# A change to a kernel

A Trainium2 kernel in Tile for eight cores. Each change is traced through the code before it is run; then its result is given, and at the end why.

## The inputs

From the reference program:

~~~python
kernel_name = 'mk_xattn_ffn_d1_seqx_r8_cacaa6'
~~~

The reference program's inputs, by name, type and shape, before any split over the cores:

~~~text
x: bfloat16 [128, 64, 128]
ctx_1024: bfloat16 [128, 64, 128]
L0_xattn_w: bfloat16 [1, 1, 128]
L0_xattn_u: bfloat16 [1, 1, 128]
L0_ffn_Ws1: bfloat16 [128, 512]
L0_ffn_bs1: bfloat16 [512]
L0_ffn_Ws2: bfloat16 [256, 128]
L0_ffn_bs2: bfloat16 [128]
L0_ffn_We1: bfloat16 [12, 128, 768]
L0_ffn_be1: bfloat16 [12, 768]
L0_ffn_We2: bfloat16 [12, 384, 128]
L0_ffn_be2: bfloat16 [12, 128]
L0_ffn_Wr: bfloat16 [128, 12]
L0_ffn_br: bfloat16 [12]
~~~

## The kernel

This version passes the check below.

~~~python
import concourse.tile as tile
from concourse import mybir, bass
from concourse.libnrt import PhysicalAddress, logical_to_physical_core_id
from concourse.replica_groups import get_dma_mask_from_physical
dt = mybir.dt
AF = mybir.ActivationFunctionType
OP = mybir.AluOpType
AX = mybir.AxisListType
F32, BF, FH = dt.float32, dt.bfloat16, dt.float16
E, CAP, TAU, LAST = 12, 256, 1.5, 2
def input_shard_spec():
    s = ("core_a", "core_b", "hbm")
    return {"x": (s, None, None), "ctx_1024": (s, None, None)}
def kernel(tc, ins, outs):
    nc = tc.nc
    V, A, T, G = nc.vector, nc.scalar, nc.tensor, nc.gpsimd
    out = outs[0]
    with (
        tc.tile_pool(name="sb", bufs=1) as sb,
        tc.tile_pool(name="wk", bufs=2) as wk,
        tc.tile_pool(name="pacc", bufs=1, space=bass.MemoryType.PSUM) as pacc,
        tc.tile_pool(name="ps", bufs=6, space=bass.MemoryType.PSUM) as ps,
    ):
        def bank(shape, dtype=F32):
            return ps.tile(shape, dtype, name="bk", tag="bk")
        c_sb = [sb.tile([128, 4, 128], BF, name="c_sb%d" % h) for h in range(2)]
        x_sb = [sb.tile([128, 4, 128], BF, name="x_sb%d" % h) for h in range(2)]
        tokv = lambda t: t.rearrange("b t d -> (b t) d").rearrange("(h p k) d -> h p k d", h=2, k=4)
        wu = sb.tile([128, 2], BF, name="wu")
        nc.scalar.dma_start(c_sb[1][:], tokv(ins["ctx_1024"])[1])
        A.preload_act_table_set("natural_log_exp_and_others")
        nc.sync.dma_start(c_sb[0][:], tokv(ins["ctx_1024"])[0])
        nc.sync.dma_start(wu[:, 0:1], ins["L0_xattn_w"].rearrange("a b c -> c (a b)"))
        nc.sync.dma_start(x_sb[0][:], tokv(ins["x"])[0])
        nc.sync.dma_start(wu[:, 1:2], ins["L0_xattn_u"].rearrange("a b c -> c (a b)"))
        nc.sync.dma_start(x_sb[1][:], tokv(ins["x"])[1])
        wr = sb.tile([128, E], BF, name="wr")
        nc.sync.dma_start(wr[:], ins["L0_ffn_Wr"][:])
        brow = sb.tile([128, 12], BF, name="brow")
        V.memset(brow[:], 0.0)
        nc.sync.dma_start(brow[0:1, :], ins["L0_ffn_br"][:].unsqueeze(0))
        ws1 = sb.tile([128, 512], BF, name="ws1")
        nc.sync.dma_start(ws1[:], ins["L0_ffn_Ws1"][:])
        ws2 = sb.tile([128, 2, 128], BF, name="ws2")
        nc.sync.dma_start(ws2[:], ins["L0_ffn_Ws2"].rearrange("(p c) d -> p c d", c=2))
        bs1 = sb.tile([128, 2, 2], BF, name="bs1")
        nc.sync.dma_start(bs1[:], ins["L0_ffn_bs1"].rearrange("(a p c) -> p a c", a=2, c=2))
        be1 = sb.tile([E, 768], BF, name="be1")
        nc.sync.dma_start(be1[:], ins["L0_ffn_be1"][:])
        b2 = sb.tile([13, 128], BF, name="b2")
        nc.sync.dma_start(b2[0:12, :], ins["L0_ffn_be2"][:])
        nc.sync.dma_start(b2[12:13, :], ins["L0_ffn_bs2"][:].unsqueeze(0))
        w1 = sb.tile([128, E, 768], BF, name="w1")
        w2 = sb.tile([128, E, 3, 128], BF, name="w2")
        for q in range(4):
            s = slice(3 * q, 3 * q + 3)
            nc.sync.dma_start(w1[:, s, :], ins["L0_ffn_We1"][s].rearrange("e d h -> d e h"))
            nc.sync.dma_start(w2[:, s], ins["L0_ffn_We2"][s].rearrange("e (p c) d -> p e c d", c=3))
        ones = sb.tile([128, 128], BF, name="ones")
        ident = sb.tile([128, 128], BF, name="ident")
        V.memset(ones[:], 1.0)
        G.affine_select(ident[:], ones[:], [[1, 128]], OP.is_equal, 0.0, base=0, channel_multiplier=-1)
        W = sb.tile([128, 9, 128], BF, name="W")
        G.tensor_copy(W[:, 3, :], ident[:])
        G.tensor_copy(W[:, 5, :], ident[:])
        onf = sb.tile([128, 256], F32, name="onf")
        V.memset(onf[:], 1.0)
        eps = sb.tile([128, 1], F32, name="eps")
        V.memset(eps[:], 1e-5)
        neg = sb.tile([128, 1], F32, name="neg")
        V.memset(neg[:], -1.0)
        idx = sb.tile([128, 208], dt.uint16, name="idx")
        V.memset(idx[:, 192:208], 0)
        c128 = sb.tile([128, 1], F32, name="c128")
        V.memset(c128[:], 128.0)
        U = sb.tile([128, 128], BF, name="U")
        G.affine_select(U[:], ones[:], [[1, 128]], OP.is_gt, 0.0, base=0, channel_multiplier=-1)
        Wd = sb.tile([128, 8, 13], BF, name="Wd")
        V.memset(Wd[:, :, 12:13], 1.0)
        io12 = sb.tile([128, E], F32, name="io12")
        G.iota(io12[:], [[1, E]], base=0, channel_multiplier=0, allow_small_or_imprecise_dtypes=True)
        vals = [sb.tile([128, 2, 8], FH, name="vals%d" % h) for h in range(2)]
        for h in range(2):
            G.iota(vals[h][:, 0, :], [[128, 4], [0, 2]], base=1 + 512 * h, channel_multiplier=1, allow_small_or_imprecise_dtypes=True)
        PE, ACT, DVE, POOL = mybir.EngineType.PE, mybir.EngineType.Activation, mybir.EngineType.DVE, mybir.EngineType.Pool
        io256 = sb.tile([128, 256, 8], FH, name="io256")
        R = sb.tile([128, 8, 8, 16], FH, name="R")
        iof = sb.tile([128, 640], FH, name="iof")
        flg = sb.tile([128, 2, 4, 2], BF, name="flg")
        late = sb.tile([1, 1], dt.int32, name="late")
        bsc = sb.tile([128, 2, 2], F32, name="bsc")
        def moreconst():
            G.iota(io256[:], [[1, 256], [0, 8]], base=0, channel_multiplier=0, allow_small_or_imprecise_dtypes=True)
            G.tensor_copy(R[:], ident[:].rearrange("p (m q) -> p m q", m=8).unsqueeze(2).to_broadcast([128, 8, 8, 16]))
            G.iota(iof[:], [[1, 640]], base=0, channel_multiplier=0, allow_small_or_imprecise_dtypes=True)
            G.tensor_copy(bsc[:], bs1[:])
        with tc.manual_schedule(engines={PE, ACT, DVE, POOL}):
            warm = bank([128, 512])
            ewp = sb.tile([128, 5], F32, name="ewp")
            dk = sb.tile([128, 256], F32, name="dk")
            acc = [pacc.tile([128, 4, 128], F32, name="acc%d" % h) for h in range(2)]
            S = [sb.tile([128, 4, 2, 128], BF, name="S%d" % h) for h in range(2)]
            FF = [sb.tile([128, 258], BF, name="FF%d" % h) for h in range(2)]
            GG = [sb.tile([128, 258], BF, name="GG%d" % h) for h in range(2)]
            xT = [sb.tile([128, 4, 128], BF, name="xT%d" % h) for h in range(2)]
            xTa = sb.tile([128, 8, 128], BF, name="xTa")
            t = {}
            def tl(name, h, shape, dtype=F32):
                t[name, h] = sb.tile(shape, dtype, name="%s_%d" % (name, h))
                return t[name, h]
            def turn(h):
                t["cT", h] = bank([128, 4, 128], BF)
                for b in range(4):
                    T.transpose(t["cT", h][:, b, :], c_sb[h][:, b, :], ident[:])
            def addx(h):
                T.matmul(acc[h][:], ident[:], x_sb[h][:], start=True, stop=False, skip_group_check=True)
            def ek(h):
                A.activation(S[h][:, :, 0, :], t["cT", h][:], AF.Exp)
            def pv(h):
                V.tensor_tensor(S[h][:, :, 1, :], t["cT", h][:], S[h][:, :, 0, :], OP.mult)
            def zs(h):
                z = t["z", h] = bank([128, 2, 256])
                for d in range(2):
                    for i in range(4):
                        b = 3 - i if d == 0 else i
                        T.matmul(z[:, d, :], W[:, b if d == 0 else 3 - b, :], S[h][:, b, :, :], start=(i == 0), stop=(i == 3))
            def scan(h):
                z = t["z", h]
                V.tensor_tensor_scan(FF[h][:, 1:257], dk[:], z[:, 0, :], 0.0, OP.mult, OP.add)
                V.tensor_tensor_scan(GG[h][:, 255::-1], dk[:], z[:, 1, ::-1], 0.0, OP.mult, OP.add)
                V.memset(FF[h][:, 0:256:16], 0.0)
            def edge(h):
                V.memset(GG[h][:, 16:258:16], 0.0)
            def stat(h, tag, src, bs):
                if ("st" + tag, h) not in t:
                    tl("st" + tag, h, [128, 4, 6])
                    tl("mv" + tag, h, [128, 4, 2])
                for b in bs:
                    V.bn_stats(t["st" + tag, h][:, b, :], src(b))
            def aggr(h, tag):
                for b in range(4):
                    V.bn_aggr(t["mv" + tag, h][:, b, :], t["st" + tag, h][:, b, :])
            def stats1(h, bs=range(4)):
                stat(h, "1", lambda b: x_sb[h][:, b, :], bs)
            def stats2(h, bs=range(4)):
                stat(h, "2", lambda b: t["xb", h][b // 2][:, b % 2, :], bs)
            def rstd(h, tag):
                rs = tl("rs" + tag, h, [128, 4])
                A.activation(rs[:], t["mv" + tag, h][:, :, 1], AF.Ln, bias=eps[:])
                A.activation(rs[:], rs[:], AF.Exp, scale=-0.5)
            def er(h):
                rs, mv = t["rs1", h], t["mv1", h]
                rn, mr = tl("rn", h, [128, 4]), tl("mr", h, [128, 4])
                tl("er", h, [128, 4, 128])
                G.tensor_scalar(rn[:], rs[:], -1.0, None, OP.mult)
                G.tensor_tensor(mr[:], mv[:, :, 0], rs[:], OP.mult)
            def er2(h, bs=range(4)):
                for b in bs:
                    A.activation(t["er", h][:, b, :], x_sb[h][:, b, :], AF.Exp, bias=t["mr", h][:, b:b + 1], scale=t["rn", h][:, b:b + 1])
            def loc(h, s):
                o = t["o%d" % s, h] = bank([128, 4, 128])
                for m in range(4):
                    T.matmul(o[:], S[h][:, m, s, :], W[:, 4 - m:8 - m, :], start=(m == 0), stop=False)
            def car(h, s):
                o = t["o%d" % s, h]
                T.matmul(o[:], FF[h][:, 128 * s:128 * s + 128], W[:, 5:9, :], start=False, stop=False)
                T.matmul(o[:], GG[h][:, 1 + 128 * s:129 + 128 * s], W[:, 0:4, :], start=False, stop=True)
            def den(h, bs=slice(0, 4)):
                if ("d2", h) not in t:
                    tl("d2", h, [128, 4, 128])
                    tl("res", h, [128, 4, 128], BF)
                V.scalar_tensor_tensor(t["d2", h][:, bs], t["er", h][:, bs], 1.0, t["o0", h][:, bs], OP.add, OP.mult)
            def inv(h, bs=slice(0, 4)):
                d2 = t["d2", h]
                A.activation(d2[:, bs], d2[:, bs], AF.Ln)
                A.activation(d2[:, bs], d2[:, bs], AF.Exp, scale=-1.0)
            def res(h, bs=slice(0, 4)):
                V.tensor_tensor(t["res", h][:, bs], t["o1", h][:, bs], t["d2", h][:, bs], OP.mult)
            hi, lo = slice(2, 4), slice(0, 2)
            def addx2(h):
                xb = t["xb", h] = [bank([128, 2, 128]), bank([128, 2, 128])]
                for i, bs in ((1, hi), (0, lo)):
                    T.matmul(xb[i][:], ident[:], x_sb[h][:, bs, :], start=True, stop=False)
            def add(h, bs):
                T.matmul(t["xb", h][bs.start // 2][:], ident[:], t["res", h][:, bs, :], start=False, stop=True)
            def addr(h):
                T.matmul(acc[h][:], ident[:], t["res", h][:], start=False, stop=False, skip_group_check=True)
            def shift(h):
                V.scalar_tensor_tensor(tl("nm", h, [128, 4])[:], t["mv2", h][:, :, 0], -1.0, t["rs2", h][:], OP.mult, OP.mult)
            def apply(h, eng, bs):
                rs, xb, nm = t["rs2", h], t["xb", h], t["nm", h]
                if ("xf", h) not in t:
                    tl("xf", h, [128, 4, 128], BF)
                    t["xp", h] = bank([128, 4, 128], BF)
                for b in bs:
                    xf, rb, nb = t["xf", h][:, b, :], rs[:, b:b + 1], nm[:, b:b + 1]
                    if eng is A:
                        A.activation(xf, xb[b // 2][:, b % 2, :], AF.Identity, bias=nb, scale=rb)
                    else:
                        V.tensor_scalar(xf, xb[b // 2][:, b % 2, :], rb, nb, OP.mult, OP.add)
            def turn2(h):
                for b in (2, 3, 0, 1):
                    T.transpose(t["xp", h][:, b, :], t["xf", h][:, b, :], ident[:])
            def evac(h):
                V.tensor_copy(xT[h][:], t["xp", h][:])
                G.tensor_copy(xTa[:, 4 * h:4 * h + 4, :], xT[h][:])
            def logit(h):
                lp = t["lp", h]
                for b in range(4):
                    T.matmul(lp[:, b, :], xT[h][:, b, :], wr[:], start=False, stop=(b == 3))
            def prelogit(h):
                t["lpb", h] = bank([128, 512])
                lp = t["lp", h] = t["lpb", h][:, 0:48].rearrange("p (b e) -> p b e", b=4)
                T.matmul(lp, ones[:], brow[:].unsqueeze(1).to_broadcast([128, 4, E]), start=True, stop=False)
            def top(h, bs=range(4)):
                if 0 in bs:
                    tl("m8", h, [128, 4, 8])
                for b in bs:
                    V.max(t["m8", h][:, b, :], t["lp", h][:, b, :])
            def where(h):
                mi = tl("mi", h, [128, 4, 8], dt.uint32)
                for b in range(4):
                    V.max_index(mi[:, b, :], t["m8", h][:, b, :], t["lp", h][:, b, :])
            def onehot(h):
                oh = tl("oh", h, [128, 4, 2, E], BF)
                V.tensor_tensor(oh[:], io12[:].unsqueeze(1).unsqueeze(1).to_broadcast([128, 4, 2, E]), t["mi", h][:, :, 0:2].unsqueeze(3).to_broadcast([128, 4, 2, E]), OP.is_equal)
            def mark(h):
                oh = t["oh", h]
                V.tensor_tensor(tl("mk", h, [128, 4, E], BF)[:], oh[:, :, 0], oh[:, :, 1], OP.add)
            def weights(h):
                m8 = t["m8", h]
                ed = tl("ed", h, [128, 4])
                G.tensor_tensor(ed[:], m8[:, :, 0], m8[:, :, 1], OP.subtract)
                A.activation(ed[:], ed[:], AF.Tanh, scale=0.5 / TAU)
                G.tensor_scalar(vals[h][:, 1, 0::2], ed[:], 0.5, 0.5, OP.mult, OP.add)
                G.tensor_scalar(vals[h][:, 1, 1::2], ed[:], -0.5, 0.5, OP.mult, OP.add)
            def precum():
                c1 = t["cum1"] = bank([128, 512])
                cum = t["cum", 1] = c1[:, 0:60].rearrange("p (b e) -> p b e", b=5)
                for b in range(4):
                    T.matmul(cum, ones[:], t["mk", 0][:, b:b + 1, :].to_broadcast([128, 5, E]), start=(b == 0), stop=False)
            def cumul(h):
                mk = t["mk", h]
                if h == 0:
                    t["cum", 0] = c0[:, 0:60].rearrange("p (b e) -> p b e", b=5)
                cum = t["cum", h]
                T.matmul(cum[:, 0:4, :], U[:], mk[:], start=(h == 0), stop=False)
                for k in (2, 1, 0):
                    n = 4 if h and k == 0 else 3 - k
                    T.matmul(cum[:, k + 1:k + 1 + n, :], ones[:], mk[:, k:k + 1, :].to_broadcast([128, n, E]), start=False, stop=(k == 0))
            def fill():
                sh = tl("sh", 1, [128, E], BF)
                A.activation(sh[:], t["cum", 1][:, 4, :], AF.Relu, bias=c128[:], scale=-1.0)
                T.matmul(t["cum", 1][:, 1:4, :], ident[:], sh[:].unsqueeze(1).to_broadcast([128, 3, E]), start=False, stop=True, skip_group_check=True)
            def payload(h):
                Bm = tl("Bm", h, [128, 2, 8, E], FH)
                G.tensor_tensor(Bm[:], t["oh", h][:].rearrange("p b k e -> p (b k) e").unsqueeze(1).to_broadcast([128, 2, 8, E]), vals[h][:].unsqueeze(3).to_broadcast([128, 2, 8, E]), OP.mult)
            wT = sb.tile([13, 8, 128], BF, name="wT")
            def gates(h):
                Bm = t["Bm", h]
                G.tensor_tensor(Wd[:, 4 * h:4 * h + 4, 0:12], Bm[:, 1, 0::2, :], Bm[:, 1, 1::2, :], OP.add)
            def turn3(to):
                for b in range(8):
                    T.transpose(to[:, b, :], Wd[:, b, :], ident[:])
            def place(h, step):
                if step == 0:
                    tmp = tl("tmp", h, [128, 4, 2, E])
                    V.tensor_tensor(tmp[:], t["cum", h][:, 0:4, :].unsqueeze(2).to_broadcast([128, 4, 2, E]), t["oh", h][:], OP.mult)
                    return
                qv = tl("qv", h, [128, 4, 2], FH)
                with nc.allow_low_precision("slot positions are integers below 2048"):
                    V.reduce_sum(qv[:], t["tmp", h][:], AX.X)
            def flag(h):
                if h == 0:
                    G.tensor_scalar(flg[:, 0, 0:3], t["qv", 0][:, 0:3], 128.0, None, OP.is_ge)
                    G.tensor_scalar(flg[:, 0, 3:4], t["qv", 0][:, 3:4], 256.0, None, OP.is_ge)
                else:
                    G.tensor_scalar(flg[:, 1], t["qv", 1][:], 256.0, None, OP.is_ge)
            def spread(h, part):
                lo = t["qv", h][:].rearrange("p b k -> p (b k)").unsqueeze(1)
                if part < 2:
                    if part == 0:
                        tl("am", h, [128, 128, 8], FH)
                    s = slice(4 * part, 4 * part + 4)
                    V.tensor_tensor(t["am", h][:, :, s], io256[:, 128 * h:128 * h + 128, 0:4], lo[:, :, s].to_broadcast([128, 128, 4]), OP.is_equal)
                else:
                    am2, o, j = tl("am2", h, [128, 128, 2], FH), 128 - 128 * h, 6 - 6 * h
                    V.tensor_tensor(am2[:], io256[:, o:o + 128, 0:2], lo[:, :, j:j + 2].to_broadcast([128, 128, 2]), OP.is_equal)
            def slots(h, part):
                if part < 2:
                    for j in range(4 * part, 4 * part + 4):
                        T.matmul(tp[:, h, :, :], t["am", h][:, :, j], t["Bm", h][:, :, j, :], start=(h + j == 0), stop=False, skip_group_check=True)
                else:
                    for j in range(2):
                        T.matmul(tp[:, 1 - h, :, :], t["am2", h][:, :, j], t["Bm", h][:, :, 6 - 6 * h + j, :], start=False, stop=(h == 1 and j == 1), skip_group_check=True)
            acts = [[sb.tile([128, 512], BF, name="acts%d%d" % (h, c)) for c in range(2)] for h in range(2)]
            def supg(h, c):
                t["pg", h, c] = bank([128, 512])
                T.matmul(t["pg", h, c][:], ws1[:, 256 + c:512:2], xT[h][:], start=True, stop=True)
            def supa(h, c):
                t["pa", h, c] = bank([128, 512])
                T.matmul(t["pa", h, c][:], ws1[:, c:256:2], xT[h][:], start=True, stop=True)
            def sup(h, c):
                supg(h, c)
                supa(h, c)
            def sact(h, c):
                gl = t["gls", h, c] = sb.tile([128, 512], BF, name="gls%d%d" % (h, c))
                A.activation(gl[:], t["pg", h, c][:], AF.Gelu, bias=bsc[:, 1, c:c + 1])
            def smul(h, c):
                V.scalar_tensor_tensor(acts[h][c][:], t["pa", h, c][:], bsc[:, 0, c:c + 1], t["gls", h, c][:], OP.add, OP.mult)
            def sdown(h):
                for b in range(4):
                    for c in range(2):
                        T.matmul(acc[h][:, b, :], acts[h][c][:, 128 * b:128 * b + 128], ws2[:, c, :], start=False, stop=False, skip_group_check=True)
            def bias2():
                for b in range(8):
                    T.matmul(acc[b // 4][:, b % 4, :], wT[:, b, :], b2[:], start=False, stop=False, skip_group_check=True)
            bcol = sb.tile([128, 72], F32, name="bcol")
            def bias(cols):
                for i in range(6):
                    o = (i // 3) * 384 + i % 3
                    T.matmul(cols[:, 12 * i:12 * i + 12], be1[:, o:o + 382:3], ident[0:E, 0:E], start=True, stop=True)
            def warmup(to, n, start=True):
                for _ in range(n):
                    T.matmul(to, ones[:], ones[:], start=start, stop=start, skip_group_check=not start)
            def ews(j, c, k):
                A.activation(ewp[:, j:j + 1], wu[:, c:c + 1], AF.Exp, scale=k)
            def diag(blk, j, eng=V):
                eng.tensor_scalar(W[:, blk, :], ident[:], ewp[:, j:j + 1], None, OP.mult)
            warmup(warm[:, 0:128], 18)
            turn(0)
            ews(0, 0, 1.0)
            ews(1, 0, 2.0)
            ek(0)
            ews(2, 0, 3.0)
            ews(3, 0, 4.0)
            diag(2, 0)
            diag(1, 1)
            turn(1)
            ek(1)
            ews(4, 1, 1.0)
            A.activation(dk[:], onf[:], AF.Copy, scale=ewp[:, 3:4])
            pv(0)
            diag(0, 2)
            stats1(0, (0, 1, 2))
            pv(1)
            stats1(0, (3,))
            aggr(0, "1")
            warmup(warm[:, 0:128], 8)
            zs(0)
            zs(1)
            diag(4, 4, G)
            G.tensor_copy(W[:, 6:9, :], W[:, 2::-1, :])
            rstd(0, "1")
            er(0)
            V.memset(dk[:, ::16], 0.0)
            stats1(1)
            aggr(1, "1")
            er2(0, (0, 1))
            rstd(1, "1")
            er(1)
            er2(0, (2, 3))
            er2(1)
            moreconst()
            loc(0, 0)
            scan(0)
            edge(0)
            loc(1, 0)
            scan(1)
            car(0, 0)
            den(0)
            edge(1)
            loc(0, 1)
            car(1, 0)
            den(1, hi)
            den(1, lo)
            inv(0)
            car(0, 1)
            res(0, hi)
            res(0, lo)
            inv(1)
            addx2(0)
            loc(1, 1)
            add(0, hi)
            add(0, lo)
            car(1, 1)
            stats2(0, (2, 3, 0, 1))
            aggr(0, "2")
            rstd(0, "2")
            res(1, hi)
            res(1, lo)
            shift(0)
            addx2(1)
            add(1, hi)
            add(1, lo)
            stats2(1, (2, 3, 0, 1))
            apply(0, A, (2, 3, 0))
            aggr(1, "2")
            rstd(1, "2")
            apply(0, V, (1,))
            addx(0)
            addx(1)
            addr(0)
            addr(1)
            turn2(0)
            prelogit(0)
            warmup(t["lpb", 0][:, 256:384], 8, False)
            shift(1)
            apply(1, A, (2, 3))
            apply(1, V, (0, 1))
            A.preload_act_table_set("gelu_and_others")
            evac(0)
            turn2(1)
            logit(0)
            prelogit(1)
            warmup(t["lpb", 1][:, 256:384], 5, False)
            evac(1)
            top(0)
            where(0)
            logit(1)
            sup(0, 0)
            c0 = t["cum0"] = bank([128, 512])
            warmup(c0[:, 256:384], 7)
            top(1, (0, 1))
            onehot(0)
            top(1, (2, 3))
            mark(0)
            where(1)
            weights(0)
            sact(0, 0)
            payload(0)
            cumul(0)
            precum()
            warmup(c0[:, 256:384], 5, False)
            onehot(1)
            mark(1)
            place(0, 0)
            place(0, 1)
            cumul(1)
            supg(0, 1)
            weights(1)
            payload(1)
            fill()
            supa(0, 1)
            sact(0, 1)
            tp4 = bank([128, 512])
            tp = tp4[:, 0:48].rearrange("p (a b e) -> p a b e", a=2, b=2)
            bias(tp4[:, 64:136])
            spread(0, 0)
            slots(0, 0)
            place(1, 0)
            spread(0, 2)
            slots(0, 2)
            place(1, 1)
            spread(0, 1)
            flag(0)
            gates(0)
            flag(1)
            gates(1)
            ip = bank([128, 512])
            supg(1, 0)
            slots(0, 1)
            sact(1, 0)
            spread(1, 0)
            slots(1, 0)
            spread(1, 2)
            slots(1, 2)
            warmup(ip[:, 256:384], 3)
            spread(1, 1)
            slots(1, 1)
            supa(1, 0)
            t16 = sb.tile([128, 2, E], FH, name="t16")
            A.activation(t16[:], tp[:, :, 0, :], AF.Relu, bias=neg[:])
            smul(0, 0)
            warmup(ip[:, 256:384], 4)
            for m in range(8):
                T.matmul(ip[:, 0:192].rearrange("p (e i m) -> p i e m", i=2, m=8)[:, :, :, m], R[:, m, :, :].rearrange("p a q -> p (a q)"), t16[:], start=True, stop=True)
            T.matmul(ip[:, 192:208], ones[:], flg[:].rearrange("p h b k -> p (h b k)"), start=True, stop=True)
            A.activation(idx[:, 0:192], ip[:, 0:192], AF.Copy)
            smul(0, 1)
            tk = sb.tile([128, 2, E], F32, name="tk")
            V.tensor_scalar(tk[:, 0, :], tp[:, 0, 0, :], -1.0, None, OP.add)
            V.tensor_scalar(tk[:, 1, :], tp[:, 1, 0, :], -385.0, None, OP.add)
            tw = sb.tile([128, 2, E], F32, name="tw")
            V.tensor_copy(tw[:], tp[:, :, 1, :])
            V.reduce_max(late[:], ip[0:1, 192:208], AX.X)
            V.tensor_copy(bcol[:], tp4[:, 64:136])
            sup(1, 1)
            sact(1, 1)
            smul(1, 0)
            smul(1, 1)
            wTp = bank([13, 8, 128], BF)
            turn3(wTp)
            A.activation(wT[:], wTp[:], AF.Copy)
            sdown(0)
            b1 = lambda i, e: bcol[:, 12 * i + e:12 * i + e + 1]
            xflat = xTa[:].rearrange("p b q -> p (b q)")
            def gather(e):
                xg = t["xg", e] = wk.tile([128, 258], BF, name="xg", bufs=5)
                G.indirect_copy(xg[:], xflat, idx[:, 16 * e:16 * e + 17], True)
            def up(e):
                xg = t["xg", e]
                act = t["act", e] = wk.tile([128, 3, CAP], BF, name="act", bufs=3)
                for c in range(3):
                    hp = bank([128, 2, CAP])
                    if e + c == 0:
                        warmup(hp[:, 0, 0:128], 1)
                    T.matmul(hp[:, 1, :], w1[:, e, 384 + c:768:3], xg[:, :CAP], start=True, stop=True)
                    T.matmul(hp[:, 0, :], w1[:, e, c:384:3], xg[:, :CAP], start=True, stop=True)
                    gl = wk.tile([128, CAP], BF, name="gl", bufs=4)
                    A.activation(gl[:], hp[:, 1, :], AF.Gelu, bias=b1(3 + c, e))
                    V.scalar_tensor_tensor(act[:, c, :], hp[:, 0, :], b1(c, e), gl[:], OP.add, OP.mult)
            def down(e):
                act = t["act", e]
                yp = bank([128, 2, 128])
                yw = t["yw", e] = wk.tile([128, 2, 128], BF, name="yw", bufs=3)
                for i in range(2):
                    for c in range(3):
                        T.matmul(yp[:, i, :], act[:, c, 128 * i:128 * i + 128], w2[:, e, c, :], start=(c == 0), stop=(c == 2))
                for i in range(2):
                    A.activation(yw[:, i, :], yp[:, i, :], AF.Copy, scale=tw[:, i, e:e + 1])
            def onto(e):
                for i in range(2):
                    cm = t["cm", e, i] = wk.tile([128, 640], BF, name="cm", bufs=6)
                    V.tensor_scalar(cm[:], iof[:], tk[:, i, e:e + 1], None, OP.is_equal)
            def combine(e):
                for i in range(2):
                    for b in range(5):
                        T.matmul(acc[(3 * i + b) // 4][:, (3 * i + b) % 4, :], t["cm", e, i][:, 128 * b:128 * b + 128], t["yw", e][:, i, :], start=False, stop=(e == E - 1 and i == 1), skip_group_check=True)
            def dense(e, h, wd, g, a):
                act = wk.tile([128, 3, 512], BF, name="dact", bufs=1)
                one = lambda ap, i: ap[:, bass.ds(e + i, 1)]
                flat = lambda ap: ap.rearrange("p a c -> p (a c)")
                src = xflat[:, 512 * h:512 * h + 512]
                for c in range(3):
                    T.matmul(g[:], flat(w1[:, bass.ds(e, 1), 384 + c:768:3]), src, start=True, stop=True)
                    T.matmul(a[:], flat(w1[:, bass.ds(e, 1), c:384:3]), src, start=True, stop=True)
                    gl = wk.tile([128, 512], BF, name="dgl", bufs=2)
                    A.activation(gl[:], g[:], AF.Gelu, bias=one(bcol, 12 * (3 + c)))
                    V.scalar_tensor_tensor(act[:, c, :], a[:], one(bcol, 12 * c), gl[:], OP.add, OP.mult)
                y = g[:].rearrange("p (b d) -> p b d", b=4)
                yw = wk.tile([128, 4, 128], BF, name="dyw", bufs=1)
                for b in range(4):
                    for c in range(3):
                        T.matmul(y[:, b, :], act[:, c, 128 * b:128 * b + 128], flat(w2[:, bass.ds(e, 1), c, :]), start=(c == 0), stop=(c == 2))
                for b in range(4):
                    A.activation(yw[:, b, :], y[:, b, :], AF.Copy, scale=one(wd, 12 * (4 * h + b)))
                T.matmul(acc[h][:], ident[:], yw[:], start=False, stop=False, skip_group_check=True)
            def overflow():
                some = nc.values_load(late[0:1, 0:1], min_val=0, max_val=1024)
                with tc.If(some > 0):
                    wd = sb.tile([128, 96], F32, name="wd")
                    md = sb.tile([128, 96], BF, name="md")
                    nd = sb.tile([1, E, 2], dt.int32, name="nd")
                    fd = sb.tile([1, 3, E], F32, name="fd")
                    lim = sb.tile([1, 2], dt.int32, name="lim")
                    dr = sb.tile([128, 2, 8, E], F32, name="dr")
                    pg, pa = bank([128, 512]), bank([128, 512])
                    cp = pg[:, 0:96].rearrange("p (e h b) -> p e h b", e=E, h=2)
                    for h in range(2):
                        V.tensor_tensor(dr[:, h], t["Bm", h][:, 1], flg[:, h].rearrange("p b k -> p (b k)").unsqueeze(2).to_broadcast([128, 8, E]), OP.mult)
                    V.tensor_tensor(wd[:].rearrange("p (h b e) -> p h b e", h=2, b=4), dr[:, :, 0:8:2], dr[:, :, 1:8:2], OP.add)
                    V.tensor_scalar(md[:], wd[:], 0.0, None, OP.is_gt)
                    T.matmul(cp, ones[:], md[:].rearrange("p (b e) -> p e b", b=8), start=True, stop=True)
                    V.reduce_sum(fd[:, 0, :], cp[0:1].rearrange("p e h b -> p e (h b)"), AX.X)
                    with nc.allow_low_precision("counts and expert numbers are small integers"):
                        V.reduce_sum(nd[:], cp[0:1], AX.X)
                        V.tensor_scalar(fd[:, 0, :], fd[:, 0, :], 0.0, None, OP.is_gt)
                        V.scalar_tensor_tensor(fd[:, 1, :], io12[0:1], 1.0, fd[:, 0, :], OP.add, OP.mult)
                        V.scalar_tensor_tensor(fd[:, 2, :], io12[0:1], -float(E), fd[:, 0, :], OP.add, OP.mult)
                        V.reduce_max(lim[:, 1:2], fd[:, 1, :], AX.X)
                        V.tensor_reduce(fd[:, 0, 0:1], fd[:, 2, :], AX.X, OP.min)
                        V.tensor_scalar(lim[:, 0:1], fd[:, 0, 0:1], float(E), None, OP.add)
                    first = nc.values_load(lim[0:1, 0:1], min_val=0, max_val=E - 1)
                    last = nc.values_load(lim[0:1, 1:2], min_val=0, max_val=E)
                    with tc.For_i(first, last, 1) as e:
                        for h in (1, 0):
                            n = nc.values_load(nd[0:1, bass.ds(e, 1), h], (PE, ACT, DVE), min_val=0, max_val=512)
                            with tc.If(n > 0):
                                dense(e, h, wd, pg, pa)
            def uph(e, i, cs=range(3)):
                rhs = t["xg", e][:, 128 * i:128 * i + 128]
                for c in cs:
                    hp = t["hp", e, i, c] = bank([128, 4, 128])
                    T.matmul(hp[:, 1], w1[:, e, 384 + c:768:3], rhs, start=True, stop=True)
                    T.matmul(hp[:, 0], w1[:, e, c:384:3], rhs, start=True, stop=True)
            def gelh(e, i):
                act = t["acth", e, i] = wk.tile([128, 3, 128], BF, name="acth", bufs=3)
                for c in range(3):
                    hp = t["hp", e, i, c]
                    gl = wk.tile([128, 128], BF, name="glh", bufs=4)
                    A.activation(gl[:], hp[:, 1], AF.Gelu, bias=b1(3 + c, e))
                    V.scalar_tensor_tensor(act[:, c, :], hp[:, 0], b1(c, e), gl[:], OP.add, OP.mult)
            def downh(e, i):
                act, yp = t["acth", e, i], t["hp", e, i, 2][:, 2]
                for c in range(3):
                    T.matmul(yp, act[:, c, :], w2[:, e, c, :], start=(c == 0), stop=(c == 2))
            def ywh(e, i, eng):
                yp = t["hp", e, i, 2][:, 2]
                yw = t["ywh", e, i] = wk.tile([128, 128], BF, name="ywh", bufs=3)
                if eng is A:
                    A.activation(yw[:], yp, AF.Copy, scale=tw[:, i, e:e + 1])
                else:
                    V.tensor_scalar(yw[:], yp, tw[:, i, e:e + 1], None, OP.mult)
            def ontoh(e, i):
                cm = t["cm", e, i] = wk.tile([128, 640], BF, name="cmh", bufs=2 * LAST)
                G.tensor_scalar(cm[:], iof[:], tk[:, i, e:e + 1], None, OP.is_equal)
            def combineh(e, i):
                for b in range(5):
                    k = 3 * i + b
                    T.matmul(acc[k // 4][:, k % 4, :], t["cm", e, i][:, 128 * b:128 * b + 128], t["ywh", e, i][:], start=False, stop=(e == E - 1 and i == (k > 2)), skip_group_check=True)
            ev = sb.tile([128, 8, 1024], BF, name="ev")
            o1, o2 = ev[:, 0, 0:384], ev[:, 0, 384:1024]
            FULL = E - LAST
            units = [(e, 2) for e in range(FULL)] + [(e, i) for i in range(2) for e in range(FULL, E)]
            gather(0)
            gather(1)
            overflow()
            assert LAST == 2
            a0, b0, a1, bb = units[FULL:]
            for s in range(FULL + 2):
                e, i = units[s]
                if i == 2:
                    up(e)
                else:
                    uph(e, i)
                    gelh(e, i)
                if s < E - 2:
                    gather(s + 2)
                if s == E - 3:
                    for u in units[FULL:]:
                        ontoh(*u)
                if s == 0:
                    sdown(1)
                if s == 1:
                    bias2()
                if 1 <= s <= FULL:
                    onto(s - 1)
                    down(s - 1)
                if s == FULL + 1:
                    downh(*a0)
                    ywh(*a0, A)
                if s >= 2:
                    combine(s - 2)
            uph(*a1)
            gelh(*a1)
            uph(*bb, (0, 1))
            downh(*b0)
            ywh(*b0, A)
            combineh(*a0)
            uph(*bb, (2,))
            gelh(*bb)
            combineh(*b0)
            A.activation(o1, acc[0][:, 0:3].rearrange("p b d -> p (b d)"), AF.Copy)
            downh(*a1)
            ywh(*a1, A)
            downh(*bb)
            ywh(*bb, V)
            combineh(*a1)
            combineh(*bb)
            V.tensor_copy(o2[:, 0:128], acc[0][:, 3])
            A.activation(o2[:, 128:640], acc[1][:].rearrange("p b d -> p (b d)"), AF.Copy)
        pace = sb.tile([128, 128], BF, name="pace")
        outv = out.rearrange("b t d -> (b t) d").rearrange("(r h p k) d -> p r h (k d)", r=8, h=2, p=128)
        part = (slice(0, 384), slice(384, 1024))
        shared = [ev[:, q, part[k]] for k in range(2) for q in range(1, 8)]
        with tc.collective(replica_groups=[list(range(8))], shared_outs=shared, sems=14) as cc:
            for arm in tc.SwitchCoreId([mybir.EngineType.Pool, mybir.EngineType.SP]):
                r = arm.logical % 8
                here = arm.pa.phys
                cores = [logical_to_physical_core_id(arm.logical - r + q, arm.node_id_4) for q in range(8)]
                if r == 0:
                    cc.wait_entry_barrier(synchronizes=shared)
                    inc = lambda q: bin(get_dma_mask_from_physical(cores[q], here)).count("1")
                    def put(rs, lo, hi, eng=nc.sync):
                        eng.dma_start(outv[:, rs, lo // 512, lo % 512:(hi - 1) % 512 + 1], ev[:, rs, lo:hi])
                    def got(k, *qs):
                        for q in qs:
                            cc.wait_inc(cc.sems[7 * k + q - 1], inc(q), acquire=[ev[:, q, part[k]]])
                    put(0, 0, 256)
                    got(0, 1)
                    put(1, 0, 256)
                    got(0, 2, 4)
                    put(slice(2, 5, 2), 0, 256)
                    got(0, 5, 6)
                    put(slice(5, 7), 0, 256)
                    put(0, 512, 1024, G)
                    got(0, 3, 7)
                    put(slice(3, 8, 4), 0, 256)
                    for q in (1, 4, 2, 5, 6, 3, 7):
                        got(1, q)
                        put(q, 512, 1024)
                        if q == 2:
                            put(slice(0, 3), 256, 512, G)
                        if q == 3:
                            put(slice(3, 7), 256, 512, G)
                    put(7, 256, 512)
                else:
                    to = PhysicalAddress.from_phys(cores[0], node_id=arm.node_id_4)
                    for sem, dst, src in ((r - 1, ev[:, r, part[0]], o1), (r + 6, ev[:, r, part[1]], o2)):
                        if r in (3, 5, 7) and sem > 6:
                            G.tensor_copy(pace[:], o2[:, 64:192])
                        cc.remote_dma(dst, src, remote_sem=cc.sems[sem],
                                      pid=to.pnc, routing_id=to.rid, dma_engine_mask=get_dma_mask_from_physical(here, cores[0]))
~~~

## The check

Each version is built for the chip and then run in the instruction-level simulator with its race detector on. The run must end, and the outputs must be finite and agree with the reference within bounds. A version can fail by a data race, a semaphore race, a deadlock, NaN or inf, wrong values, a read of memory that it has not written, or a refusal by the build. The simulator fills memory that was never written with NaN and refuses most reads of bytes that still belong to an earlier tile. Tile gives a tile its slot at its first write; tiles of one tag take their slots in the order in which the code first writes them, while other ready work may be reordered; a deadlock over slots is found when the kernel is built.

## Change 1, to the kernel above

~~~diff
--- before.py
+++ after.py
@@ -224,9 +224,6 @@
             def onehot(h):
                 oh = tl("oh", h, [128, 4, 2, E], BF)
                 V.tensor_tensor(oh[:], io12[:].unsqueeze(1).unsqueeze(1).to_broadcast([128, 4, 2, E]), t["mi", h][:, :, 0:2].unsqueeze(3).to_broadcast([128, 4, 2, E]), OP.is_equal)
-            def mark(h):
-                oh = t["oh", h]
-                V.tensor_tensor(tl("mk", h, [128, 4, E], BF)[:], oh[:, :, 0], oh[:, :, 1], OP.add)
             def weights(h):
                 m8 = t["m8", h]
                 ed = tl("ed", h, [128, 4])
@@ -237,17 +234,19 @@
             def precum():
                 c1 = t["cum1"] = bank([128, 512])
                 cum = t["cum", 1] = c1[:, 0:60].rearrange("p (b e) -> p b e", b=5)
-                for b in range(4):
-                    T.matmul(cum, ones[:], t["mk", 0][:, b:b + 1, :].to_broadcast([128, 5, E]), start=(b == 0), stop=False)
+                for i in range(8):
+                    T.matmul(cum, ones[:], t["oh", 0][:, i // 2, i % 2:i % 2 + 1, :].to_broadcast([128, 5, E]), start=(i == 0), stop=False)
             def cumul(h):
-                mk = t["mk", h]
+                oh = t["oh", h]
                 if h == 0:
                     t["cum", 0] = c0[:, 0:60].rearrange("p (b e) -> p b e", b=5)
                 cum = t["cum", h]
-                T.matmul(cum[:, 0:4, :], U[:], mk[:], start=(h == 0), stop=False)
-                for k in (2, 1, 0):
-                    n = 4 if h and k == 0 else 3 - k
-                    T.matmul(cum[:, k + 1:k + 1 + n, :], ones[:], mk[:, k:k + 1, :].to_broadcast([128, n, E]), start=False, stop=(k == 0))
+                for k in range(2):
+                    T.matmul(cum[:, 0:4, :], U[:], oh[:, :, k, :], start=(h + k == 0), stop=False)
+                for b in (2, 1, 0):
+                    n = 4 if h and b == 0 else 3 - b
+                    for k in range(2):
+                        T.matmul(cum[:, b + 1:b + 1 + n, :], ones[:], oh[:, b, k:k + 1, :].to_broadcast([128, n, E]), start=False, stop=(b == 0 and k == 1))
             def fill():
                 sh = tl("sh", 1, [128, E], BF)
                 A.activation(sh[:], t["cum", 1][:, 4, :], AF.Relu, bias=c128[:], scale=-1.0)
@@ -276,7 +275,7 @@
                     G.tensor_scalar(flg[:, 0, 3:4], t["qv", 0][:, 3:4], 256.0, None, OP.is_ge)
                 else:
                     G.tensor_scalar(flg[:, 1], t["qv", 1][:], 256.0, None, OP.is_ge)
-            def spread(h, part):
+            def spread(h, part, eng=V):
                 lo = t["qv", h][:].rearrange("p b k -> p (b k)").unsqueeze(1)
                 if part < 2:
                     if part == 0:
@@ -285,7 +284,7 @@
                     V.tensor_tensor(t["am", h][:, :, s], io256[:, 128 * h:128 * h + 128, 0:4], lo[:, :, s].to_broadcast([128, 128, 4]), OP.is_equal)
                 else:
                     am2, o, j = tl("am2", h, [128, 128, 2], FH), 128 - 128 * h, 6 - 6 * h
-                    V.tensor_tensor(am2[:], io256[:, o:o + 128, 0:2], lo[:, :, j:j + 2].to_broadcast([128, 128, 2]), OP.is_equal)
+                    eng.tensor_tensor(am2[:], io256[:, o:o + 128, 0:2], lo[:, :, j:j + 2].to_broadcast([128, 128, 2]), OP.is_equal)
             def slots(h, part):
                 if part < 2:
                     for j in range(4 * part, 4 * part + 4):
@@ -420,11 +419,10 @@
             logit(1)
             sup(0, 0)
             c0 = t["cum0"] = bank([128, 512])
-            warmup(c0[:, 256:384], 7)
+            warmup(c0[:, 256:384], 5)
             top(1, (0, 1))
             onehot(0)
             top(1, (2, 3))
-            mark(0)
             where(1)
             weights(0)
             sact(0, 0)
@@ -432,15 +430,15 @@
             cumul(0)
             precum()
             warmup(c0[:, 256:384], 5, False)
+            place(0, 0)
             onehot(1)
-            mark(1)
-            place(0, 0)
             place(0, 1)
             cumul(1)
             supg(0, 1)
+            fill()
             weights(1)
+            flag(0)
             payload(1)
-            fill()
             supa(0, 1)
             sact(0, 1)
             tp4 = bank([128, 512])
@@ -448,22 +446,21 @@
             bias(tp4[:, 64:136])
             spread(0, 0)
             slots(0, 0)
+            spread(0, 1)
             place(1, 0)
             spread(0, 2)
-            slots(0, 2)
             place(1, 1)
-            spread(0, 1)
-            flag(0)
-            gates(0)
-            flag(1)
-            gates(1)
             ip = bank([128, 512])
             supg(1, 0)
             slots(0, 1)
+            slots(0, 2)
             sact(1, 0)
+            spread(1, 2, G)
+            flag(1)
+            gates(0)
+            gates(1)
             spread(1, 0)
             slots(1, 0)
-            spread(1, 2)
             slots(1, 2)
             warmup(ip[:, 256:384], 3)
             spread(1, 1)
@@ -472,7 +469,7 @@
             t16 = sb.tile([128, 2, E], FH, name="t16")
             A.activation(t16[:], tp[:, :, 0, :], AF.Relu, bias=neg[:])
             smul(0, 0)
-            warmup(ip[:, 256:384], 4)
+            warmup(ip[:, 256:384], 3)
             for m in range(8):
                 T.matmul(ip[:, 0:192].rearrange("p (e i m) -> p i e m", i=2, m=8)[:, :, :, m], R[:, m, :, :].rearrange("p a q -> p (a q)"), t16[:], start=True, stop=True)
             T.matmul(ip[:, 192:208], ones[:], flg[:].rearrange("p h b k -> p (h b k)"), start=True, stop=True)
~~~

### Trace

1. The diff, hunk by hunk.
 - `mark` is deleted, so the name `mk` and its two SBUF tiles go.
 - `precum` becomes eight matmuls on `t["oh", 0]` into `c1[:, 0:60]`; `cumul` becomes two `U` matmuls plus six `ones` matmuls on `oh`, into the banks `c0` and `c1`.
 - `spread` gains `eng=V`, used only in part 2.
 - `warmup(c0...)` goes from 7 to 5, and the `mark(0)` call goes.
 - `place(0, 0)` moves before `onehot(1)`; `mark(1)` goes; `fill()` moves before `weights(1)`; `flag(0)` moves between `weights(1)` and `payload(1)`.
 - `spread(0, 1)` and `slots(0, 2)` are reordered; `spread(1, 2, G)` goes to GpSimd, ahead of `flag(1)` and the gates.
 - The later warmup on `ip` goes from 4 to 3.

2. Does any reader of `mk` remain? `t["mk", ...]` occurred only in `precum` and `cumul`, and both are rewritten to `oh`. `md` in `overflow` is its own tile. `oh` is written by `onehot(0)` before `cumul(0)` and `precum()`, and by `onehot(1)` before `cumul(1)`. No orphaned name remains.

3. Shapes in `precum`: `t["oh", 0][:, i // 2, i % 2:i % 2 + 1, :]` is [128, 1, 12], broadcast to [128, 5, 12], against `cum` of 5 x 12 columns. Trip i=0 takes b=0, k=0 with start; i=3 takes b=1, k=1; i=7 takes b=3, k=1. The sum over i is the sum over b of oh0+oh1, which is the old `mk` sum. The operands are 0 or 1 in bf16 and the sums are fp32, so values are exact.

4. Shapes and flags in `cumul`: `oh[:, :, k, :]` is [128, 4, 12] with a row step of 24 elements, into `cum[:, 0:4, :]`. For h=0, k=0 has `start=(h + k == 0)` true, clearing the bank's bits and overwriting columns 0 to 47; k=1 adds. Does a second start wipe the first half? At k=1, h+k is 1, so no. For h=1, k=0 also gives 1, so the base from `precum` is kept. The Trainium skill's PSUM page says a matmul without the first flag adds where the bit is set; all 60 columns of `c1` were set by `precum`.

5. The `ones` matmuls: b=2 gives n=1, cum[3:4]; b=1 gives n=2, cum[2:4]; b=0 gives n=3, cum[1:4] for h=0 and n=4, cum[1:5] for h=1. Each runs for k=0 and 1. Stop comes at b=0, k=1, the last matmul issued, over the same columns as the old stop. Could splitting `mk` change the rank of a token? The two experts of one token are distinct, so `mk` was exactly oh0+oh1 and the product is linear. The counts are equal.

6. The bank `c0`: five warmups with start precede `cumul(0)`, in columns 256:384. `cumul(0)` then clears the bits; `warmup(c0[:, 256:384], 5, False)` overwrites once and adds four times, finite and never read. `place(0, 0)` reads columns 0 to 47 after that warmup in the code, so the same-bank dependency orders VectorE behind TensorE.

7. Engine order, asked as a possible cycle. VectorE: place(0,0), onehot(1), place(0,1). `place(0, 0)` waits for the PE's `cumul(0)`, `precum` and warmup, which need only `oh0`. PE's `cumul(1)` then waits for `onehot(1)`, which waits only for `where(1)` and place(0,0). The PE never waits on something behind its own wait, so no cycle.

8. `fill()` before `weights(1)`: ACT runs Relu on `cum[:, 4]` after `cumul(1)`, then Tanh. PE order is cumul(1), supg(0,1), the fill matmul, supa(0,1). The fill matmul needs `sh` from ACT, and ACT's earlier work is `sact(0, 0)`, already fed. GpSimd's subtract for `weights(1)` needs `m8` from `top(1)`. Closed.

9. `flag(0)` reads `qv0`, written by `place(0, 1)`, which is earlier in the code and depends on no later GpSimd work. `payload(1)` follows with `oh1` and `vals[1]` written. `flg[:, 0, 0:3]` and `[3:4]` together cover all four blocks, so `flg` is complete before the PE reads it, `flag(1)` filling the other half.

10. `tp` accumulation. `bias(tp4[:, 64:136])` uses starts first and leaves finished data. slots(0,0) j=0 starts and clears the bank's bits; data in 64:136 stays. Then slots(0,1) adds to `tp[:, 0]`, slots(0,2) first-touches `tp[:, 1]` with clear bits and overwrites, slots(1,0) adds, slots(1,2) adds to `tp[:, 0]` and slots(1,1) ends. Only the order of sums differs. Each slot column gets at most one nonzero contribution, so sums are unaffected.

11. `am` and `am2`: spread(0,0) creates `am0`, spread(0,1) fills columns 4:8, spread(0,2) makes `am2_0`, all before their slots. `spread(1, 2, G)` makes `am2_1` from `io256[:, 0:128, 0:2]` (o=0) and `lo[:, :, 0:2]` (j=0); `qv1` is written by `place(1, 1)` above, `io256` by GpSimd in `moreconst`. slots(1,2) reads it later in the code, so Tile adds the wait.

12. Is the GpSimd operand form legal? All three tensors are SBUF fp16, 3-D, with a step-0 broadcast like that of `payload`. GpSimd already runs two-input `tensor_tensor` there, and `is_equal` as an op in `ontoh`. PSUM is not touched, and the Trainium skill's GPSIMD page forbids PSUM access. The same page warns of stale reads between Pool cores across partitions; here each partition reads its own. Nothing refuses it on the printed lines.

13. PSUM slots, six of `bk`. First writes run lpb1, pg00, pa00, c0, c1, pg01, pa01, tp4, pg10, ip, pa10. At pg10 the bank of `c0` frees after `place(0, 0)`, now earlier than before. At `ip` and pa10, pg01 frees after `sact(0, 1)` and c1 after `place(1, 0)`, which needs only `fill`. Live at pa10: pa00, pa01, tp4, pg10, ip, pa10, six in all. pg11 waits for `sact(1, 0)` on ACT, whose input `supg(1, 0)` is earlier. No cycle.

14. The GpSimd queue: spread(1,2), flag(1), gates(0), gates(1). `turn3` reads `Wd` much later, and `slots(1, 2)` needs only the first of these. spread(1,2) waits for VectorE's `place(1, 1)`, which waits on nothing later on GpSimd.

15. Weighing: no fault was met. The riskiest new access is the GpSimd `is_equal` into `am2_1`, closed by `place(1, 1)` standing before it and `slots(1, 2)` after it. Residual doubt lies in builder checks on that operand form. The forecast is a pass.

Verdict before the run: it passes the check (chance of passing: 88 in 100).

### Result

The version was refused by the build.

~~~text
AssertionError: tensor_tensor on nc.gpsimd: is_equal with in0 dt.float16, in1 dt.float16 and out dt.float16 has no Pool-engine datapath: with a floating-point out the Pool engine runs only pow, or add, subtract and mult on floating-point inputs (neuron-cc: NCC_IBIR766 "the Pool engine only supports pow/add/subtract/mult for float TensorTensor", or NCC_IXCG966 / NCC_IXCG083 when in0 is a 32- or 64-bit integer); use nc.vector.tensor_tensor
~~~

## Trying a fix

The build refuses a `tensor_tensor` on `nc.gpsimd` with `is_equal` and fp16 operands and output: for a floating-point output the Pool engine runs only pow, or add, subtract and mult. The call `spread(1, 2, G)` sets it off. It sends the line `eng.tensor_tensor(am2[:], ...)` to GpSimd, where `io256`, `qv` and `am2` are all `FH`. Step 12 argued from the `is_equal` in `ontoh`, but that is a `tensor_scalar`. Every other GpSimd `tensor_tensor` uses subtract, mult or add. A repair has to form the same 0 or 1 mask with permitted operations. Returning the call to VectorE would do, but gives up the move. Subtracting the two operands and comparing the difference with 0.0 by `tensor_scalar` keeps it on GpSimd.

~~~diff
--- before.py
+++ after.py
@@ -285,5 +285,9 @@
                 else:
                     am2, o, j = tl("am2", h, [128, 128, 2], FH), 128 - 128 * h, 6 - 6 * h
-                    eng.tensor_tensor(am2[:], io256[:, o:o + 128, 0:2], lo[:, :, j:j + 2].to_broadcast([128, 128, 2]), OP.is_equal)
+                    if eng is G:
+                        G.tensor_tensor(am2[:], io256[:, o:o + 128, 0:2], lo[:, :, j:j + 2].to_broadcast([128, 128, 2]), OP.subtract)
+                        G.tensor_scalar(am2[:], am2[:], 0.0, None, OP.is_equal)
+                    else:
+                        V.tensor_tensor(am2[:], io256[:, o:o + 128, 0:2], lo[:, :, j:j + 2].to_broadcast([128, 128, 2]), OP.is_equal)
             def slots(h, part):
                 if part < 2:
~~~

Subtract on fp16 inputs is in the message's permitted list, and `ontoh` already builds an `is_equal` by `tensor_scalar` on GpSimd. Positions are integers below 2048, so the differences are exact in fp16 and zero only for equal values. The second instruction rewrites `am2` in place on the same partitions, and Tile orders it before `slots(1, 2)`. No tile is added. The remaining risk is a rule on the fp16 output of that comparison, or a fault in the reordering that the build refusal hid. Chance of passing: 86 in 100.

The patched version passed the check.

The run confirms that the subtract and the `tensor_scalar` compare build on GpSimd and that the outputs stay within bounds; the patched version was not run on a chip. The patch cures the fault, because the refused instruction is gone and the mask is the same. It gives up the single instruction: GpSimd now issues two there, ahead of `flag(1)` and the gates. The printed code shows no other Pool `tensor_tensor` with a compare.

## Why change 1 failed

What decides is the instruction form together with the operation and the output dtype: a compare of two floating-point tensors into a floating-point output has no datapath on the Pool engine. The rule comes from the build's message. Before the change this line was `V.tensor_tensor`, and VectorE takes the same compare in parts 0 and 1 of `spread`, which is what kept it legal.

The trace in hindsight. Step 12 went wrong. It closed on "GpSimd already runs two-input `tensor_tensor` there, and `is_equal` as an op in `ontoh`", joining two facts about two instruction forms. No Pool line of the passing kernel combines `tensor_tensor` with a compare. That pattern is a warning, not a proof; the exact rule appears in the message. The step also ended on "Nothing refuses it on the printed lines", which took the absence of a printed refusal for permission. Step 15 named builder checks on that operand form as its residual doubt, which was the right place to look.

Step 13 stands. A slot is given at the first write, and `supg(1, 0)` writes `pg10` before the warmup writes `ip`, as its list has it. Its count of six live banks at `pa10` is right, and the patched version keeps the same order of first writes.

To carry over. When a change moves an elementwise instruction to GpSimd, check the triple of instruction form, ALU op and output dtype together: for a `tensor_tensor` with a floating-point output the message allows only pow, or add, subtract and mult on floating-point inputs, and a compare in `tensor_scalar` proves nothing about it.
